# Whole four-stage hybrid block in raw Bass: RoPE attention, tree FFN, latent-KV attention, tree FFN, with manual semaphores

A Trainium2 kernel in raw Bass, reviewed for correctness before it was run.

## The reference

~~~python
import numpy as np
import jax
import jax.numpy as jnp
def _softmax(x, axis=-1):
    return jax.nn.softmax(x, axis=axis)
def _gelu(x):
    return jax.nn.gelu(x, approximate=True)
def _silu(x):
    return jax.nn.silu(x)
def _sigmoid(x):
    return jax.nn.sigmoid(x)
def _layernorm(x, axis=-1, eps=1e-05):
    m = jnp.mean(x, axis=axis, keepdims=True)
    v = jnp.var(x, axis=axis, keepdims=True)
    return (x - m) / jnp.sqrt(v + eps)
def _scatter_add(tgt, idx, src, axis=0):
    return tgt.at[idx].add(src)
def _segment_sum(src, seg, n):
    return jax.ops.segment_sum(src, seg, n)
kernel_name = 'mk_hybrid_d1_jaxref_r8_6236e2'
def setup_inputs(seed: int=0):
    np.random.seed(seed)
    _w = jnp.asarray
    def _L0_attn_a_setup():
        import jax, jax.numpy as jnp
        import numpy as np
        ROPE_THETA = 10000.0
        N_HEAD = 16
        def _rope(x, theta):
            T, D = (x.shape[-2], x.shape[-1])
            pos = jnp.arange(T, dtype=jnp.float32)
            inv_freq = 1.0 / theta ** (jnp.arange(0, D, 2, dtype=jnp.float32) / D)
            freqs = pos[:, None] * inv_freq[None, :]
            cos = jnp.cos(freqs).astype(x.dtype)[None, None]
            sin = jnp.sin(freqs).astype(x.dtype)[None, None]
            x_even = x[..., ::2]
            x_odd = x[..., 1::2]
            rot = jnp.stack((x_even * cos - x_odd * sin, x_even * sin + x_odd * cos), axis=-1)
            return rot.reshape(x.shape)
        key = jax.random.key(seed)
        ks = jax.random.split(key, 5)
        B, T, E = (4, 256, 128)
        s = 0.02
        return {'x': jax.random.normal(ks[0], (B, T, E), jnp.float32), 'Wqkv': jax.random.normal(ks[1], (E, 3 * E), jnp.float32) * s, 'bqkv': jax.random.normal(ks[2], (3 * E,), jnp.float32) * s, 'Wproj': jax.random.normal(ks[3], (E, E), jnp.float32) * s, 'bproj': jax.random.normal(ks[4], (E,), jnp.float32) * s}
    _L0_attn_a_in = _L0_attn_a_setup()
    def _L0_attn_b_setup():
        import jax, jax.numpy as jnp
        import numpy as np
        B, T, C = (64, 32, 128)
        N_HEAD, HEAD_SIZE, KV_RANK = (16, 64, 128)
        BLOCK_SIZE = 32
        key = jax.random.key(seed)
        ks = jax.random.split(key, 5)
        HD = N_HEAD * HEAD_SIZE
        def init(k, shape):
            fan_in = shape[0]
            bound = 1.0 / np.sqrt(fan_in)
            return jax.random.uniform(k, shape, jnp.float32, -bound, bound)
        return {'x': jax.random.normal(ks[0], (B, T, C), jnp.float32), 'w_kv_down': init(ks[1], (C, KV_RANK)), 'w_kv_up': init(ks[2], (KV_RANK, 2 * HD)), 'w_q': init(ks[3], (C, HD)), 'w_out': init(ks[4], (HD, C))}
    _L0_attn_b_in = _L0_attn_b_setup()
    def _L0_ffn_setup():
        import jax, jax.numpy as jnp
        import numpy as np
        DIM = 128
        DEPTH = 7
        PAR = 8
        N_NODES = 2 ** (DEPTH + 1) - 1
        WIDTH = PAR * N_NODES
        key = jax.random.key(seed)
        k1, k2, k3, k4 = jax.random.split(key, 4)
        init_k = float(np.sqrt(1.0 / DIM))
        init_k2 = float(np.sqrt(1.0 / ((DEPTH + 1) * PAR)))
        oldx = jax.random.normal(k1, (4, 256, DIM), dtype=jnp.float32)
        W_in = jax.random.uniform(k2, (WIDTH, DIM), jnp.float32, -init_k, init_k)
        b_in = jax.random.uniform(k3, (WIDTH,), jnp.float32, -init_k, init_k)
        W_out = jax.random.uniform(k4, (DIM, WIDTH), jnp.float32, -init_k2, init_k2)
        return {'oldx': oldx, 'W_in': W_in, 'b_in': b_in, 'W_out': W_out}
    _L0_ffn_in = _L0_ffn_setup()
    _d = {'L0_attn_a_x': _L0_attn_a_in['x'], 'L0_attn_a_Wqkv': _L0_attn_a_in['Wqkv'], 'L0_attn_a_bqkv': _L0_attn_a_in['bqkv'], 'L0_attn_a_Wproj': _L0_attn_a_in['Wproj'], 'L0_attn_a_bproj': _L0_attn_a_in['bproj'], 'L0_attn_b_w_kv_down': _L0_attn_b_in['w_kv_down'], 'L0_attn_b_w_kv_up': _L0_attn_b_in['w_kv_up'], 'L0_attn_b_w_q': _L0_attn_b_in['w_q'], 'L0_attn_b_w_out': _L0_attn_b_in['w_out'], 'L0_ffn_W_in': _L0_ffn_in['W_in'], 'L0_ffn_b_in': _L0_ffn_in['b_in'], 'L0_ffn_W_out': _L0_ffn_in['W_out']}
    _x0 = _d['L0_attn_a_x']
    _d['L0_attn_a_x'] = jax.random.normal(jax.random.fold_in(jax.random.key(seed), 1), (1, 2048, 128), dtype=_x0.dtype)
    del _x0
    return _d
def reference(L0_attn_a_x, L0_attn_a_Wqkv, L0_attn_a_bqkv, L0_attn_a_Wproj, L0_attn_a_bproj, L0_attn_b_w_kv_down, L0_attn_b_w_kv_up, L0_attn_b_w_q, L0_attn_b_w_out, L0_ffn_W_in, L0_ffn_b_in, L0_ffn_W_out):
    def _L0_attn_a_ref(x, Wqkv, bqkv, Wproj, bproj):
        import jax, jax.numpy as jnp
        import numpy as np
        ROPE_THETA = 10000.0
        N_HEAD = 16
        def _rope(x, theta):
            T, D = (x.shape[-2], x.shape[-1])
            pos = jnp.arange(T, dtype=jnp.float32)
            inv_freq = 1.0 / theta ** (jnp.arange(0, D, 2, dtype=jnp.float32) / D)
            freqs = pos[:, None] * inv_freq[None, :]
            cos = jnp.cos(freqs).astype(x.dtype)[None, None]
            sin = jnp.sin(freqs).astype(x.dtype)[None, None]
            x_even = x[..., ::2]
            x_odd = x[..., 1::2]
            rot = jnp.stack((x_even * cos - x_odd * sin, x_even * sin + x_odd * cos), axis=-1)
            return rot.reshape(x.shape)
        B, T, E = x.shape
        H = N_HEAD
        D = E // H
        qkv = x @ Wqkv + bqkv
        q, k, v = jnp.split(qkv, 3, axis=-1)
        q = q.reshape(B, T, H, D).transpose(0, 2, 1, 3)
        k = k.reshape(B, T, H, D).transpose(0, 2, 1, 3)
        v = v.reshape(B, T, H, D).transpose(0, 2, 1, 3)
        q = _rope(q, ROPE_THETA)
        k = _rope(k, ROPE_THETA)
        scores = jnp.einsum('bhqd,bhkd->bhqk', q, k) * D ** (-0.5)
        causal = jnp.tril(jnp.ones((T, T), dtype=bool))
        scores = jnp.where(causal[None, None], scores, -jnp.inf)
        weights = jax.nn.softmax(scores, axis=-1)
        out = jnp.einsum('bhqk,bhkd->bhqd', weights, v)
        out = out.transpose(0, 2, 1, 3).reshape(B, T, E)
        return out @ Wproj + bproj
    def _L0_attn_b_ref(x, w_kv_down, w_kv_up, w_q, w_out):
        import jax, jax.numpy as jnp
        import numpy as np
        B, T, C = (64, 32, 128)
        N_HEAD, HEAD_SIZE, KV_RANK = (16, 64, 128)
        BLOCK_SIZE = 32
        Bx, Tx, Cx = x.shape
        HD = N_HEAD * HEAD_SIZE
        latent_kv = x @ w_kv_down
        kv = latent_kv @ w_kv_up
        k, v = (kv[..., :HD], kv[..., HD:])
        k = k.reshape(Bx, Tx, N_HEAD, HEAD_SIZE)
        v = v.reshape(Bx, Tx, N_HEAD, HEAD_SIZE)
        q = (x @ w_q).reshape(Bx, Tx, N_HEAD, HEAD_SIZE)
        scale = HEAD_SIZE ** (-0.5)
        att = jnp.einsum('bqhd,bkhd->bhqk', q, k) * scale
        causal = jnp.tril(jnp.ones((Tx, Tx), dtype=bool))
        att = jnp.where(causal, att, -jnp.inf)
        att = jax.nn.softmax(att, axis=-1)
        y = jnp.einsum('bhqk,bkhd->bqhd', att, v)
        y = y.reshape(Bx, Tx, HD)
        return y @ w_out
    def _L0_ffn_ref(oldx, W_in, b_in, W_out):
        import jax, jax.numpy as jnp
        import numpy as np
        DIM = 128
        DEPTH = 7
        PAR = 8
        N_NODES = 2 ** (DEPTH + 1) - 1
        WIDTH = PAR * N_NODES
        x = oldx.reshape(-1, DIM)
        B = x.shape[0]
        logits = x @ W_in.T + b_in
        decisions = (logits > 0).astype(jnp.int32).reshape(B, PAR, N_NODES)
        acts = jax.nn.silu(logits).reshape(B, PAR, N_NODES)
        current = jnp.zeros((B, PAR), dtype=jnp.int32)
        dmap = jax.nn.one_hot(current, N_NODES, dtype=acts.dtype)
        for d in range(DEPTH):
            cur_platform = 2 ** d - 1
            next_platform = 2 ** (d + 1) - 1
            moves = jnp.take_along_axis(decisions, current[..., None], axis=2)[..., 0]
            current = (current - cur_platform) * 2 + moves + next_platform
            dmap = dmap + jax.nn.one_hot(current, N_NODES, dtype=acts.dtype)
        masked = acts * jax.lax.stop_gradient(dmap)
        out = masked.reshape(B, WIDTH) @ W_out.T
        return out.reshape(oldx.shape)
    x = L0_attn_a_x
    x = x + _L0_attn_a_ref(_layernorm(x, axis=-1), L0_attn_a_Wqkv, L0_attn_a_bqkv, L0_attn_a_Wproj, L0_attn_a_bproj)
    x = x + _L0_ffn_ref(_layernorm(x, axis=-1), L0_ffn_W_in, L0_ffn_b_in, L0_ffn_W_out)
    x = x + _L0_attn_b_ref(_layernorm(x, axis=-1), L0_attn_b_w_kv_down, L0_attn_b_w_kv_up, L0_attn_b_w_q, L0_attn_b_w_out)
    x = x + _L0_ffn_ref(_layernorm(x, axis=-1), L0_ffn_W_in, L0_ffn_b_in, L0_ffn_W_out)
    return x
_drawn_inputs = setup_inputs
def setup_inputs(seed=0):
    import zlib
    import numpy as np
    out = dict(_drawn_inputs(seed))
    spreads = {}
    factors = {'L0_attn_a_Wqkv': 3.117, 'L0_attn_b_w_q': 3.457}
    for name, (base, spread) in spreads.items():
        noise = np.random.default_rng([zlib.crc32(name.encode()), seed]).standard_normal(out[name].shape)
        drawn = base * np.exp(spread * noise) if base else spread * noise
        out[name] = jnp.asarray(drawn.astype(out[name].dtype))
    for name, factor in factors.items():
        out[name] = (out[name] * factor).astype(out[name].dtype)
    return out
~~~

## The kernel

A first version; none has passed the check yet.

The kernel keeps the 2048-token residual in SBUF and runs four layer-normed stages on it: 16-head RoPE attention, the binary-tree FFN, the latent-KV attention, and the tree FFN again. Each attention loops over heads in software-pipelined form. While one head's scores, exponentials and value products run, the next head's operands and row maxima are prepared, and the negated maximum enters the score matmul as extra contraction rows. Attention A splits q and k into three bf16 parts to get near-fp32 scores at bf16 cost, and the tree FFN turns routing into a count matmul compared with the number of right turns. Engines are ordered by counting semaphores, with initial credits standing for free buffers.

~~~python
from contextlib import ExitStack
import concourse.bass as bass
from concourse import mybir
F32 = mybir.dt.float32
BF16 = mybir.dt.bfloat16
ALU = mybir.AluOpType
ACT = mybir.ActivationFunctionType
AX = mybir.AxisListType
P = 128
T = 2048
E = 128
NT = T // P
C = 512
NC = T // C
TPC = C // P
H = 16
DA = E // H
DB = 64
EPS = 1e-5
NEG = -1e30
LOWEST = -3e38
TREES = 8
DEPTH = 7
PARTS = 3
UNITS = [(j, kt) for j in range(NC) for kt in range(TPC * (j + 1))]
PIECES = [(i, ch) for i in range(NT) for ch in range(i // TPC + 1)]
NU = len(UNITS)
NP = len(PIECES)
LAST_UNIT = {j: max(n for n, u in enumerate(UNITS) if u[0] == j) for j in range(NC)}
FIRST_MAX, END_MAX = 8, 36
TURN = 37
PV_LAG = 2
NPB = 4
def pieces_at(n):
    span = END_MAX - FIRST_MAX
    if not FIRST_MAX <= n < END_MAX:
        return range(0)
    return range((n - FIRST_MAX) * NP // span, (n + 1 - FIRST_MAX) * NP // span)
PAIRS = [(0, 0), (0, 1), (1, 0), (1, 1), (0, 2), (2, 0)]
class Arena:
    def __init__(self, whole):
        self.whole, self.at = whole, 0
    def take(self, words):
        a = self.whole[:, self.at:self.at + words]
        self.at += words
        return a
    def f32(self, *dims):
        n = 1
        for d in dims:
            n *= d
        return shaped(self.take(n), dims)
    def bf16(self, *dims):
        n = 1
        for d in dims:
            n *= d
        return shaped(self.take(n // 2).bitcast(BF16), dims)
def shaped(ap, dims):
    if len(dims) == 1:
        return ap
    if len(dims) == 2:
        return ap.rearrange("p (a b) -> p a b", b=dims[1])
    return ap.rearrange("p (a b c) -> p a b c", b=dims[1], c=dims[2])
class Chain:
    def __init__(self, eng, sem):
        self.eng, self.sem, self.n = eng, sem, 0
    def link(self, ins):
        ins.then_inc(self.sem, 1)
        self.n += 1
        self.eng.wait_ge(self.sem, self.n)
class Norm:
    def __init__(self, name, sem, g):
        self.g = g
        self.var_ready = sem(f"{name}_var_ready")
        self.std_ready = sem(f"{name}_std_ready")
        self.rows_ready = sem(f"{name}_rows_ready")
        self.turned = sem(f"{name}_turned")
        self.xT_ready = sem(f"{name}_xT_ready")
        self.own = sem(f"{name}_own")
    def vector(self, nc, dve):
        g, chain = self.g, Chain(dve, self.own)
        for t in range(NT):
            last = nc.vector.bn_stats(g.stats[:, t, :], g.x[:, t, :])
        chain.link(last)
        for t in range(NT):
            last = nc.vector.bn_aggr(g.mv[:, t, :], g.stats[:, t, :])
        chain.link(last)
        nc.vector.tensor_scalar(g.ve, g.mv[:, :, 1], EPS, None, ALU.add).then_inc(self.var_ready, 1)
        dve.wait_ge(self.std_ready, 1)
        chain.link(nc.vector.reciprocal(g.rstd, g.std))
        for c in range(NC):
            if c >= 2:
                dve.wait_ge(self.turned, c - 1)
            for t in range(TPC):
                n = TPC * c + t
                last = nc.vector.tensor_scalar(g.xn[:, c % 2, t * P:(t + 1) * P], g.x[:, n, :],
                                               g.mv[:, n, 0:1], g.rstd[:, n:n + 1],
                                               ALU.subtract, ALU.mult)
            last.then_inc(self.rows_ready, 1)
    def scalar(self, nc, act):
        g = self.g
        act.wait_ge(self.var_ready, 1)
        nc.scalar.activation(g.std, g.ve, ACT.Sqrt).then_inc(self.std_ready, 1)
        for c in range(NC):
            act.wait_ge(self.turned, c + 1)
            nc.scalar.activation(g.xnT[:, c * C:(c + 1) * C], g.bank[c % 2][:, :], ACT.Copy)\
                .then_inc(self.xT_ready, 1)
    def tensor(self, nc, pe):
        g = self.g
        for c in range(NC):
            pe.wait_ge(self.rows_ready, c + 1)
            if c >= 2:
                pe.wait_ge(self.xT_ready, c - 1)
            for t in range(TPC):
                last = nc.tensor.transpose(g.bank[c % 2][:, t * P:(t + 1) * P],
                                           g.xn[:, c % 2, t * P:(t + 1) * P], g.ident)
            last.then_inc(self.turned, 1)
class Attention:
    ROWS = None
    ST_CREDIT = 1
    def __init__(self, name, sem, g):
        self.g = g
        self.st_ready = sem(f"{name}_scores_ready")
        self.exp_done = sem(f"{name}_exp_done")
        self.pv_done = sem(f"{name}_pv_done")
        self.norm_done = sem(f"{name}_norm_done")
        self.mx_ready = sem(f"{name}_mx_ready")
        self.mx_done = sem(f"{name}_mx_done")
        self.negm_ready = sem(f"{name}_negm_ready")
        self.mt_ready = sem(f"{name}_mt_ready")
        self.mt_taken = sem(f"{name}_mt_taken")
        self.rows_in = sem(f"{name}_rows_in")
        self.own = sem(f"{name}_own")
        self.consts = sem(f"{name}_consts")
    def vector_credits(self, nc):
        nc.vector.sem_inc(self.norm_done, 2)
        nc.vector.sem_inc(self.mx_done, 2)
        nc.vector.sem_inc(self.mt_taken, 1)
    def vector_step(self, nc, dve, s, main, prep):
        g, D, b = self.g, self.D, self.parity(s)
        for n in range(NU):
            if prep:
                hp = s + 1
                for m in pieces_at(n):
                    i, ch = PIECES[m]
                    w = self.piece_width(m)
                    dve.wait_ge(self.mx_ready, hp * NP + m + 1)
                    nc.vector.tensor_reduce(g.mpart[:, i, ch:ch + 1], self.sm[m % 2][:, 0:w],
                                            axis=AX.X, op=ALU.max).then_inc(self.mx_done, 1)
                    if m == NP - 1:
                        dve.wait_ge(self.mx_done, hp * NP + NP + 2)
                        nc.vector.tensor_reduce(g.negm, g.mpart, axis=AX.X, op=ALU.max,
                                                negate=True).then_inc(self.negm_ready, 1)
                if n == TURN:
                    dve.wait_ge(self.mt_ready, hp + 1)
                    dve.wait_ge(self.rows_in, self.ROWS * (hp + 1))
                    self.take_rows(nc, dve, hp)
            if main and n >= PV_LAG:
                self.normalise(nc, dve, s, n - PV_LAG)
        if main:
            for n in range(NU - PV_LAG, NU):
                self.normalise(nc, dve, s, n)
    def normalise(self, nc, dve, s, n):
        g, D = self.g, self.D
        j = UNITS[n][0]
        if n != LAST_UNIT[j]:
            return
        pv = self.pv[j % 2]
        dve.wait_ge(self.pv_done, s * NU + n + 1 + NPB)
        dve.wait_ge(self.norm_done, s * NC + j + 1)
        nc.vector.reciprocal(g.rcp[:, j % 2, :], pv[:, :, D]).then_inc(self.own, 1)
        dve.wait_ge(self.own, self.own_count(s, j))
        nc.vector.tensor_tensor(self.att[:, TPC * j:TPC * (j + 1), bass.ds(s * D, D)], pv[:, :, 0:D],
                                g.rcp[:, j % 2, :].unsqueeze(2).to_broadcast([P, TPC, D]),
                                ALU.mult).then_inc(self.norm_done, 1)
    def own_count(self, s, j):
        return s * NC + j + 1
    def scalar_credits(self, nc):
        nc.scalar.sem_inc(self.exp_done, 2)
    def scalar_step(self, nc, act, s, main, prep):
        g, b = self.g, self.parity(s)
        for n, (j, kt) in enumerate(UNITS):
            off = max(0, kt - TPC * j) * P
            if main:
                act.wait_ge(self.st_ready, s * NU + n + 1 + self.ST_CREDIT)
                act.wait_ge(self.pv_done, s * NU + n + 1)
                nc.scalar.activation(g.pb[:, n % NPB, off:C], self.st[n % 2][:, off:C], ACT.Exp,
                                     scale=self.D ** -0.5).then_inc(self.exp_done, 1)
            if prep:
                self.scalar_prepare(nc, act, s, n)
    def tensor_credits(self, nc):
        nc.tensor.sem_inc(self.st_ready, self.ST_CREDIT)
        nc.tensor.sem_inc(self.pv_done, NPB)
    def piece_width(self, m):
        i, ch = PIECES[m]
        return min(C, (i + 1) * P - ch * C)
    def tensor_step(self, nc, pe, s, main, prep):
        g, b = self.g, self.parity(s)
        for n, (j, kt) in enumerate(UNITS):
            if main:
                if n == 0:
                    pe.wait_ge(self.rows_in, self.ROWS * (s + 2))
                off = max(0, kt - TPC * j) * P
                pe.wait_ge(self.exp_done, s * NU + n + 1)
                out = self.st[n % 2]
                mm = nc.tensor.matmul(out[:, off:C], self.k_main[b][:, kt * P:(kt + 1) * P],
                                      self.q_main[b][:, j * C + off:(j + 1) * C],
                                      start=True, stop=kt < TPC * j)
                if kt >= TPC * j:
                    mm = nc.tensor.matmul(out[:, off:off + P], g.identb, g.mask_kq,
                                          start=False, stop=True)
                mm.then_inc(self.st_ready, 1)
            if prep:
                hp = s + 1
                self.tensor_prepare(nc, pe, s, n)
                for m in pieces_at(n):
                    if m == 0:
                        self.wait_operands(pe, hp)
                    i, ch = PIECES[m]
                    w = self.piece_width(m)
                    pe.wait_ge(self.mx_done, hp * NP + m + 1)
                    out = self.sm[m % 2]
                    last = ch == i // TPC
                    mm = nc.tensor.matmul(out[:, 0:w], self.q_max[1 - b][:, i * P:(i + 1) * P],
                                          self.k_max[1 - b][:, ch * C:ch * C + w],
                                          start=True, stop=not last)
                    if last:
                        mm = nc.tensor.matmul(out[:, w - P:w], g.identb, g.mask_qk,
                                              start=False, stop=True)
                    mm.then_inc(self.mx_ready, 1)
                if n == TURN:
                    pe.wait_ge(self.negm_ready, hp + 1)
                    pe.wait_ge(self.mt_taken, hp + 1)
                    self.wait_turn_bank(pe, hp)
                    nc.tensor.transpose(self.aux[0][0:NT, 0:P], g.negm, g.ident)\
                        .then_inc(self.mt_ready, 1)
            if main and n >= PV_LAG:
                self.pv_unit(nc, pe, s, n - PV_LAG)
        if main:
            for n in range(NU - PV_LAG, NU):
                self.pv_unit(nc, pe, s, n)
    def pv_unit(self, nc, pe, s, n):
        g, b, D = self.g, self.parity(s), self.D
        j, kt = UNITS[n]
        if n == 0:
            self.wait_values(pe, s)
        if kt == 0:
            pe.wait_ge(self.norm_done, s * NC + j + 1)
        pe.wait_ge(self.exp_done, s * NU + n + 3)
        for ql in range(max(0, kt - TPC * j), TPC):
            mm = nc.tensor.matmul(self.pv[j % 2][:, ql, :], g.pb[:, n % NPB, ql * P:(ql + 1) * P],
                                  self.v[b][:, kt, :], start=kt == 0 and ql == 0,
                                  stop=kt == TPC * j + ql, skip_group_check=True)
        mm.then_inc(self.pv_done, 1)
    def parity(self, s):
        return self.par
    def run(self, eng, step):
        self.par = 1
        step(-1, False, True)
        with eng.Fori(0, H // 2 - 1) as u:
            for self.par in range(2):
                step(u * 2 + self.par, True, True)
        self.par = 0
        step(H - 2, True, True)
        self.par = 1
        step(H - 1, True, False)
class AttentionA(Attention):
    D = DA
    KM = len(PAIRS) * DA
    KB = KM + PARTS
    ROWS = 16 * PARTS
    STAGE = 16 * 2 * len(PAIRS)
    def __init__(self, name, sem, g, arena):
        super().__init__(name, sem, g)
        self.tables = arena.f32(2, T)
        self.split = [arena.bf16(PARTS, T) for _ in range(2)]
        self.stack = [[arena.bf16(T) for _ in range(2)] for _ in range(2)]
        self.vall = arena.f32(NT, E)
        self.att = arena.f32(NT, E)
        vb = arena.f32(2, NT, DA + 1)
        self.v = [vb[:, i, :, :] for i in range(2)]
        self.tmp = arena.f32(2, 3, C)
        self.res = arena.f32(2, 2, C)
        self.mrow = arena.f32(3, P)
        self.mparts = arena.bf16(PARTS, P)
        B = g.bank
        self.st, self.sm, self.aux = B[0:2], B[2:4], B[6:8]
        self.pv = [B[4 + i][:, 0:TPC * (DA + 1)].rearrange("p (t d) -> p t d", d=DA + 1) for i in range(2)]
        q, k = self.stack
        self.q_main, self.k_main = [a[0:self.KB] for a in q], [a[0:self.KB] for a in k]
        self.q_max, self.k_max = [a[0:self.KM] for a in q], [a[0:self.KM] for a in k]
        self.tables_in = sem(f"{name}_tables_in")
        self.proj_ready = sem(f"{name}_proj_ready")
        self.rope_done = sem(f"{name}_rope_done")
        self.vproj_ready = sem(f"{name}_vproj_ready")
        self.vproj_taken = sem(f"{name}_vproj_taken")
        self.staged = sem(f"{name}_staged")
        self.spilled = sem(f"{name}_spilled")
        self.v_ready = sem(f"{name}_v_ready")
        self.rope_own = sem(f"{name}_rope_own")
        self.row_own = sem(f"{name}_row_own")
    def tensor_project(self, nc, pe, ln):
        g = self.g
        n = 0
        pe.wait_ge(ln.xT_ready, NC)
        for which in range(2):
            for c in range(NC):
                if n >= 2:
                    pe.wait_ge(self.rope_done, n - 1)
                for turned in range(2):
                    mm = nc.tensor.matmul(g.bank[2 * (n % 2) + turned][:, :],
                                          g.wa[:, 2 * which + turned, :], g.xnT[:, c * C:(c + 1) * C],
                                          start=True, stop=True)
                mm.then_inc(self.proj_ready, 1)
                n += 1
        for c in range(NC):
            if c >= 2:
                pe.wait_ge(self.vproj_taken, c - 1)
            for t in range(TPC):
                mm = nc.tensor.matmul(g.bank[4 + c % 2][:, t * E:(t + 1) * E],
                                      g.xnT[:, (c * TPC + t) * P:(c * TPC + t + 1) * P],
                                      g.wa[:, 4, :], start=True, stop=True)
            mm.then_inc(self.vproj_ready, 1)
    def vector_project(self, nc, dve):
        g, chain = self.g, Chain(dve, self.rope_own)
        for i in range(2):
            chain.link(nc.vector.memset(self.stack[1][i][32:self.KB, :], 1.0))
            chain.link(nc.vector.memset(self.v[i], 1.0))
        nc.vector.memset(g.mpart, LOWEST).then_inc(self.consts, 1)
        dve.wait_ge(self.consts, 1)
        dve.wait_ge(self.tables_in, 32)
        n = 0
        for which in range(2):
            for c in range(NC):
                cols = slice(c * C, (c + 1) * C)
                tmp, res = self.tmp[:, n % 2], self.res[:, n % 2]
                dve.wait_ge(self.proj_ready, n + 1)
                for turned in range(2):
                    ins = nc.vector.scalar_tensor_tensor(
                        out=tmp[:, turned, :], in0=g.bank[2 * (n % 2) + turned][:, :],
                        scalar=g.ba[:, 2 * which + turned:2 * which + turned + 1],
                        in1=self.tables[:, turned, cols], op0=ALU.add, op1=ALU.mult)
                chain.link(ins)
                ins = nc.vector.tensor_tensor(tmp[:, 2, :], tmp[:, 0, :], tmp[:, 1, :], ALU.add)
                chain.link(ins)
                sp = self.split[which]
                chain.link(nc.vector.tensor_copy(sp[:, 0, cols], tmp[:, 2, :]))
                chain.link(nc.vector.tensor_tensor(res[:, 0, :], tmp[:, 2, :], sp[:, 0, cols], ALU.subtract))
                chain.link(nc.vector.tensor_copy(sp[:, 1, cols], res[:, 0, :]))
                chain.link(nc.vector.tensor_tensor(res[:, 1, :], res[:, 0, :], sp[:, 1, cols], ALU.subtract))
                nc.vector.tensor_copy(sp[:, 2, cols], res[:, 1, :]).then_inc(self.rope_done, 1)
                dve.wait_ge(self.rope_done, n + 1)
                n += 1
        for c in range(NC):
            dve.wait_ge(self.vproj_ready, c + 1)
            nc.vector.tensor_tensor(
                self.vall[:, c * TPC:(c + 1) * TPC, :],
                g.bank[4 + c % 2][:, :].rearrange("p (t e) -> p t e", e=E),
                g.bv.unsqueeze(1).to_broadcast([P, TPC, E]), ALU.add).then_inc(self.vproj_taken, 1)
    def sync_spill(self, sp):
        for which in range(2):
            sp.wait_ge(self.rope_done, NC * (which + 1))
            for part in range(PARTS):
                sp.dma_start(self.spill[which, part], self.split[which][:, part, :]).then_inc(self.spilled, 16)
        sp.wait_ge(self.spilled, 16 * 2 * PARTS)
    def sync_stage(self, sp, s):
        hp, b = s + 1, 1 - self.par
        for which in range(2):
            for r, pair in enumerate(PAIRS):
                sp.dma_start(self.stack[which][b][r * DA:(r + 1) * DA, :],
                             self.spill[which, pair[which], bass.ds(hp * DA, DA), :])\
                    .then_inc(self.staged, 16)
    def sync_step(self, nc, sp, s, main, prep):
        if not prep:
            return
        hp = s + 1
        if main:
            sp.wait_ge(self.st_ready, s * NU + self.ST_CREDIT)
        self.sync_stage(sp, s)
        sp.wait_ge(self.mt_taken, hp + 2)
        b = 1 - self.par
        for r in range(PARTS):
            sp.dma_start(self.stack[0][b][self.KM + r:self.KM + r + 1, :].rearrange("p (t q) -> p t q", q=P),
                         self.mparts[0:NT, r, :]).then_inc(self.rows_in, 16)
    def scalar_prepare(self, nc, act, s, n):
        if n != 0:
            return
        hp, b = s + 1, 1 - self.par
        if isinstance(s, int) and s < 0:
            act.wait_ge(self.vproj_taken, NC)
            act.wait_ge(self.consts, 1)
        else:
            act.wait_ge(self.pv_done, s * NU + NPB)
        nc.scalar.activation(self.v[b][:, :, 0:DA], self.vall[:, :, bass.ds(hp * DA, DA)], ACT.Copy)\
            .then_inc(self.v_ready, 1)
    def tensor_prepare(self, nc, pe, s, n):
        pass
    def wait_operands(self, pe, hp):
        pe.wait_ge(self.staged, self.STAGE * (hp + 1))
    def wait_turn_bank(self, pe, hp):
        pass
    def wait_values(self, pe, s):
        pe.wait_ge(self.v_ready, s + 1)
    def take_rows(self, nc, dve, hp):
        m, mp = self.mrow[0:NT], self.mparts[0:NT]
        steps = [lambda: nc.vector.tensor_copy(m[:, 0, :], self.aux[0][0:NT, 0:P]),
                 lambda: nc.vector.tensor_copy(mp[:, 0, :], m[:, 0, :]),
                 lambda: nc.vector.tensor_tensor(m[:, 1, :], m[:, 0, :], mp[:, 0, :], ALU.subtract),
                 lambda: nc.vector.tensor_copy(mp[:, 1, :], m[:, 1, :]),
                 lambda: nc.vector.tensor_tensor(m[:, 2, :], m[:, 1, :], mp[:, 1, :], ALU.subtract)]
        for i, step in enumerate(steps):
            step().then_inc(self.row_own, 1)
            dve.wait_ge(self.row_own, hp * len(steps) + i + 1)
        nc.vector.tensor_copy(mp[:, 2, :], m[:, 2, :]).then_inc(self.mt_taken, 1)
class AttentionB(Attention):
    D = DB
    KM = DB
    KB = DB + 1
    ROWS = 16
    GROUPS = 3 * NC
    AT = list(range(8)) + [10, 14, 18, 22]
    def __init__(self, name, sem, g, arena):
        super().__init__(name, sem, g)
        self.att = arena.f32(NT, H * DB)
        self.latT = arena.f32(T)
        self.wh = arena.f32(2, 3, DB)
        vb = arena.f32(2, NT, DB + 1)
        self.v = [vb[:, i, :, :] for i in range(2)]
        self.mrow = arena.f32(P)
        self.reuse_from = arena.at
        q, k = ([arena.f32(T) for _ in range(2)] for _ in range(2))
        qb, kb = ([arena.bf16(T) for _ in range(2)] for _ in range(2))
        self.q, self.k = q, k
        B = g.bank
        self.st, self.sm, self.aux = B[0:2], B[2:4], B[6:8]
        self.pv = [B[4 + i][:, 0:TPC * (DB + 1)].rearrange("p (t d) -> p t d", d=DB + 1) for i in range(2)]
        self.q_main, self.k_main = [a[0:self.KB] for a in q], [a[0:self.KB] for a in k]
        self.q_max, self.k_max = [a[0:self.KM] for a in qb], [a[0:self.KM] for a in kb]
        self.lat_ready = sem(f"{name}_lat_ready")
        self.lat_taken = sem(f"{name}_lat_taken")
        self.wh_in = sem(f"{name}_wh_in")
        self.proj_ready = sem(f"{name}_proj_ready")
        self.proj_taken = sem(f"{name}_proj_taken")
    def tensor_project(self, nc, pe, ln):
        g = self.g
        pe.wait_ge(ln.xT_ready, NC)
        for c in range(NC):
            if c >= 2:
                pe.wait_ge(self.lat_taken, c - 1)
            nc.tensor.matmul(g.bank[c % 2][:, :], g.wdown, g.xnT[:, c * C:(c + 1) * C],
                             start=True, stop=True).then_inc(self.lat_ready, 1)
        pe.wait_ge(self.lat_taken, NC)
    def scalar_project(self, nc, act):
        g = self.g
        for c in range(NC):
            act.wait_ge(self.lat_ready, c + 1)
            nc.scalar.activation(self.latT[:, c * C:(c + 1) * C], g.bank[c % 2][:, :], ACT.Copy)\
                .then_inc(self.lat_taken, 1)
        act.wait_ge(self.consts, 1)
    def vector_project(self, nc, dve):
        for i in range(2):
            nc.vector.memset(self.k[i][DB:DB + 1, :], 1.0)
            nc.vector.memset(self.v[i], 1.0)
        nc.vector.memset(self.g.mpart, LOWEST).then_inc(self.consts, 1)
        dve.wait_ge(self.consts, 1)
    def scalar_credits(self, nc):
        super().scalar_credits(nc)
        nc.scalar.sem_inc(self.proj_taken, 2)
    def sync_credits(self, nc):
        pass
    def sync_weights(self, sp, hp, b):
        g = self.g
        sp.dma_start(self.wh[:, b, 0, :], g.w_q[:, bass.ds(hp * DB, DB)]).then_inc(self.wh_in, 16)
        sp.dma_start(self.wh[:, b, 1, :], g.w_up[:, bass.ds(hp * DB, DB)]).then_inc(self.wh_in, 16)
        sp.dma_start(self.wh[:, b, 2, :], g.w_up[:, bass.ds(hp * DB + H * DB, DB)]).then_inc(self.wh_in, 16)
    def sync_step(self, nc, sp, s, main, prep):
        if not prep:
            return
        hp, b = s + 1, 1 - self.par
        if main:
            sp.wait_ge(self.st_ready, s * NU + self.ST_CREDIT)
        self.sync_weights(sp, hp, b)
        sp.wait_ge(self.mt_taken, hp + 2)
        sp.dma_start(self.q[b][DB:DB + 1, :].rearrange("p (t q) -> p t q", q=P),
                     self.mrow[0:NT, :]).then_inc(self.rows_in, 16)
    def tensor_prepare(self, nc, pe, s, n):
        if n not in self.AT:
            return
        g, hp, b = self.g, s + 1, 1 - self.par
        k = self.AT.index(n)
        which, c = divmod(k, NC)
        out = self.aux[k % 2]
        if k == 0:
            pe.wait_ge(self.wh_in, 48 * (hp + 1))
            pe.wait_ge(self.mt_taken, hp + 1)
        pe.wait_ge(self.proj_taken, hp * self.GROUPS + k + 1)
        if which < 2:
            mm = nc.tensor.matmul(out[0:DB, :], self.wh[:, b, which, :],
                                  (g.xnT, self.latT)[which][:, c * C:(c + 1) * C], start=True, stop=True)
        else:
            for t in range(TPC):
                mm = nc.tensor.matmul(out[:, t * DB:(t + 1) * DB],
                                      self.latT[:, (c * TPC + t) * P:(c * TPC + t + 1) * P],
                                      self.wh[:, b, 2, :], start=True, stop=True)
        mm.then_inc(self.proj_ready, 1)
    def scalar_prepare(self, nc, act, s, n):
        if n not in self.AT:
            return
        hp, b = s + 1, 1 - self.par
        k = self.AT.index(n)
        which, c = divmod(k, NC)
        bank = self.aux[k % 2]
        act.wait_ge(self.proj_ready, hp * self.GROUPS + k + 1)
        if which < 2:
            cols = slice(c * C, (c + 1) * C)
            nc.scalar.activation((self.q, self.k)[which][b][0:DB, cols], bank[0:DB, :], ACT.Copy)
            nc.scalar.activation((self.q_max, self.k_max)[which][b][:, cols], bank[0:DB, :], ACT.Copy)\
                .then_inc(self.proj_taken, 1)
        else:
            nc.scalar.activation(self.v[b][:, c * TPC:(c + 1) * TPC, 0:DB],
                                 bank[:, 0:TPC * DB].rearrange("p (t d) -> p t d", d=DB), ACT.Copy)\
                .then_inc(self.proj_taken, 1)
    def wait_operands(self, pe, hp):
        pe.wait_ge(self.proj_taken, hp * self.GROUPS + 2 * NC + 2)
    def wait_turn_bank(self, pe, hp):
        pe.wait_ge(self.proj_taken, (hp + 1) * self.GROUPS + 2)
    def wait_values(self, pe, s):
        pe.wait_ge(self.proj_taken, (s + 1) * self.GROUPS + 2)
    def take_rows(self, nc, dve, hp):
        nc.vector.tensor_copy(self.mrow[0:NT, :], self.aux[0][0:NT, 0:P]).then_inc(self.mt_taken, 1)
class OutProj:
    def __init__(self, name, sem, g, arena, KT, att, w, bias, done, done_at):
        self.g, self.KT, self.att, self.w, self.bias = g, KT, att, w, bias
        self.done, self.done_at = done, done_at
        self.rows = arena.f32(2, KT * P)
        self.cols = arena.f32(2, KT * P)
        self.staged = sem(f"{name}_staged")
        self.turned = sem(f"{name}_turned")
        self.taken = sem(f"{name}_taken")
        self.y_ready = sem(f"{name}_y_ready")
        self.added = sem(f"{name}_added")
        self.bias_own = sem(f"{name}_bias_own")
        B = g.bank
        self.tb = [B[0:2], B[2:4]]
        self.yb = B[4:6]
    def run(self, eng, first, second):
        first(0, 0)
        with eng.Fori(0, NT // 2 - 1) as u:
            first(u * 2 + 1, 1)
            second(u * 2, 0)
            first(u * 2 + 2, 0)
            second(u * 2 + 1, 1)
        first(NT - 1, 1)
        second(NT - 2, 0)
        second(NT - 1, 1)
    def scalar(self, nc, act):
        nc.scalar.sem_inc(self.staged, 1)
        act.wait_ge(self.done, self.done_at)
        def stage(t, b):
            act.wait_ge(self.turned, t + 1)
            nc.scalar.activation(self.rows[:, b, :], self.att[:, bass.ds(t, 1), :], ACT.Copy)\
                .then_inc(self.staged, 1)
        self.run(act, stage, lambda t, b: None)
    def tensor(self, nc, pe):
        nc.tensor.sem_inc(self.turned, 2)
        nc.tensor.sem_inc(self.y_ready, 2)
        def turn(t, b):
            pe.wait_ge(self.staged, t + 2)
            pe.wait_ge(self.taken, t + 1)
            for k in range(self.KT):
                mm = nc.tensor.transpose(self.tb[b][k // TPC][:, k % TPC * P:(k % TPC + 1) * P],
                                         self.rows[:, b, k * P:(k + 1) * P], self.g.ident)
            mm.then_inc(self.turned, 1)
        def product(t, b):
            pe.wait_ge(self.taken, t + 3)
            pe.wait_ge(self.added, t + 1)
            for k in range(self.KT):
                mm = nc.tensor.matmul(self.yb[b][:, 0:E], self.cols[:, b, k * P:(k + 1) * P],
                                      self.w[:, k, :], start=k == 0, stop=k == self.KT - 1)
            mm.then_inc(self.y_ready, 1)
        self.run(pe, turn, product)
    def vector(self, nc, dve):
        g = self.g
        nc.vector.sem_inc(self.taken, 2)
        nc.vector.sem_inc(self.added, 2)
        def take(t, b):
            dve.wait_ge(self.turned, t + 3)
            dve.wait_ge(self.y_ready, t + 1)
            halves = range(0, self.KT, TPC)
            for k in halves:
                w = min(self.KT - k, TPC) * P
                ins = nc.vector.tensor_copy(self.cols[:, b, k * P:k * P + w], self.tb[b][k // TPC][:, 0:w])
            ins.then_inc(self.taken, 1)
        def add(t, b):
            dve.wait_ge(self.y_ready, t + 3)
            if self.bias is not None:
                nc.vector.tensor_tensor(g.x[:, bass.ds(t, 1), :], g.x[:, bass.ds(t, 1), :],
                                        self.bias.unsqueeze(1), ALU.add).then_inc(self.bias_own, 1)
                dve.wait_ge(self.bias_own, t + 1)
            nc.vector.tensor_tensor(g.x[:, bass.ds(t, 1), :], self.yb[b][:, 0:E].unsqueeze(1),
                                    g.x[:, bass.ds(t, 1), :], ALU.add).then_inc(self.added, 1)
        self.run(dve, take, add)
        dve.wait_ge(self.added, NT + 2)
class TreeFFN:
    def __init__(self, name, sem, g, arena):
        self.g = g
        self.act = arena.f32(2, 2, C)
        self.msk = arena.f32(2, 2, C)
        self.dec = arena.bf16(2, C)
        B = g.bank
        self.lg = [B[0:2], B[2:4]]
        self.cnt = B[4:6]
        self.y = B[6]
        self.lg_ready = sem(f"{name}_lg_ready")
        self.silu_done = sem(f"{name}_silu_done")
        self.dec_done = sem(f"{name}_dec_done")
        self.cnt_ready = sem(f"{name}_cnt_ready")
        self.mask_done = sem(f"{name}_mask_done")
        self.out_done = sem(f"{name}_out_done")
        self.added = sem(f"{name}_added")
    def tensor(self, nc, pe, ln):
        g = self.g
        nc.tensor.sem_inc(self.cnt_ready, 4)
        nc.tensor.sem_inc(self.out_done, 2)
        pe.wait_ge(ln.xT_ready, NC)
        with pe.Fori(0, NC) as c:
            for p in range(TREES + 2):
                if p < TREES:
                    G = c * TREES + p
                    pe.wait_ge(self.silu_done, G * 2 + 2)
                    pe.wait_ge(self.dec_done, G + 1)
                    for leaf in range(2):
                        nc.tensor.matmul(self.lg[p % 2][leaf][:, :], g.win[:, 2 * p + leaf, :],
                                         g.xnT[:, bass.ds(c * C, C)], start=True, stop=True)\
                            .then_inc(self.lg_ready, 1)
                if 1 <= p <= TREES:
                    G = c * TREES + p - 1
                    pe.wait_ge(self.dec_done, G + 3)
                    pe.wait_ge(self.mask_done, G * 2 + 4)
                    for leaf in range(2):
                        nc.tensor.matmul(self.cnt[leaf][:, :], g.anc[:, leaf, :],
                                         self.dec[:, (p - 1) % 2, :], start=True, stop=True)\
                            .then_inc(self.cnt_ready, 1)
                if p >= 2:
                    r = p - 2
                    G = c * TREES + r
                    if r == 0:
                        pe.wait_ge(self.added, c + 1)
                    pe.wait_ge(self.mask_done, G * 2 + 6)
                    for leaf in range(2):
                        for t in range(TPC):
                            mm = nc.tensor.matmul(
                                self.y[:, t * E:(t + 1) * E], self.msk[:, r % 2, leaf, t * P:(t + 1) * P],
                                g.wout[:, 2 * r + leaf, :], start=r == 0 and leaf == 0 and t == 0,
                                stop=r == TREES - 1 and leaf == 1, skip_group_check=True)
                    mm.then_inc(self.out_done, 1)
    def scalar(self, nc, act):
        g = self.g
        nc.scalar.sem_inc(self.silu_done, 4)
        with act.Fori(0, NC) as c:
            for p in range(TREES):
                G = c * TREES + p
                act.wait_ge(self.mask_done, G * 2 + 2)
                for leaf in range(2):
                    act.wait_ge(self.lg_ready, G * 2 + leaf + 1)
                    nc.scalar.activation(self.act[:, p % 2, leaf, :], self.lg[p % 2][leaf][:, :], ACT.Silu,
                                         bias=g.bin[:, 2 * p + leaf:2 * p + leaf + 1])\
                        .then_inc(self.silu_done, 1)
    def vector(self, nc, dve):
        g = self.g
        nc.vector.sem_inc(self.dec_done, 2)
        nc.vector.sem_inc(self.mask_done, 4)
        nc.vector.sem_inc(self.added, 1)
        with dve.Fori(0, NC) as c:
            for p in range(TREES + 1):
                if p < TREES:
                    G = c * TREES + p
                    dve.wait_ge(self.silu_done, G * 2 + 5)
                    dve.wait_ge(self.cnt_ready, G * 2 + 2)
                    nc.vector.tensor_scalar(self.dec[:, p % 2, :], self.lg[p % 2][0][:, :],
                                            g.bin[:, 2 * p:2 * p + 1], 0.0, ALU.add, ALU.is_gt)\
                        .then_inc(self.dec_done, 1)
                if p >= 1:
                    q = p - 1
                    G = c * TREES + q
                    dve.wait_ge(self.silu_done, G * 2 + 6)
                    dve.wait_ge(self.out_done, G + 1)
                    for leaf in range(2):
                        dve.wait_ge(self.cnt_ready, G * 2 + 5 + leaf)
                        nc.vector.scalar_tensor_tensor(
                            out=self.msk[:, q % 2, leaf, :], in0=self.cnt[leaf][:, :],
                            scalar=g.nright[:, leaf:leaf + 1], in1=self.act[:, q % 2, leaf, :],
                            op0=ALU.is_equal, op1=ALU.mult).then_inc(self.mask_done, 1)
            dve.wait_ge(self.out_done, c * TREES + TREES + 2)
            nc.vector.tensor_tensor(g.x[:, bass.ds(c * TPC, TPC), :],
                                    self.y[:, :].rearrange("p (t e) -> p t e", e=E),
                                    g.x[:, bass.ds(c * TPC, TPC), :], ALU.add).then_inc(self.added, 1)
        dve.wait_ge(self.added, NC + 1)
class Shared:
    pass
def hybrid_kernel(nc, t, out):
    with ExitStack() as ctx:
        def sb(name, shape, dt):
            return ctx.enter_context(nc.sbuf_tensor(name, shape, dt))
        def sem(name):
            return ctx.enter_context(nc.semaphore(name))
        g = Shared()
        g.bank = [ctx.enter_context(nc.psum_tensor(f"bank{i}", [P, C], F32)) for i in range(8)]
        g.w_q, g.w_up = t["w_q"], t["w_up"]
        x = sb("x", [P, NT, E], F32)
        xnT = sb("xnT", [P, T], F32)
        win = sb("win", [P, 2 * TREES, P], F32)
        wout = sb("wout", [P, 2 * TREES, E], F32)
        wob = sb("wob", [P, H * DB // P, E], F32)
        wa = sb("wa", [P, 5, E], F32)
        wdown = sb("wdown", [P, P], F32)
        wproj = sb("wproj", [P, 1, E], F32)
        ba = sb("ba", [P, 4], F32)
        bv = sb("bv", [P, E], F32)
        bproj = sb("bproj", [P, E], F32)
        bin_ = sb("bin", [P, 2 * TREES], F32)
        ident = sb("ident", [P, P], F32)
        identb = sb("identb", [P, P], BF16)
        masks = sb("masks", [P, 2, P], BF16)
        anc = sb("anc", [P, 2, P], BF16)
        nright = sb("nright", [P, 2], F32)
        stats = sb("stats", [P, NT, 6], F32)
        mv = sb("mv", [P, NT, 2], F32)
        ve = sb("ve", [P, NT], F32)
        std = sb("std", [P, NT], F32)
        rstd = sb("rstd", [P, NT], F32)
        mpart = sb("mpart", [P, NT, NC], F32)
        negm = sb("negm", [P, NT], F32)
        rcp = sb("rcp", [P, 2, TPC], F32)
        words = H * DB * NT + T + 2 * 3 * DB + 2 * NT * (DB + 1) + P + 4 * T + 2 * T
        arena_t = sb("arena", [P, words], F32)
        pb = sb("pb", [P, NPB, C], F32)
        g.x, g.xnT, g.win, g.wout, g.wa, g.wdown = x, xnT, win, wout, wa, wdown[:, :]
        g.ba, g.bv, g.bin = ba, bv[:, :], bin_
        g.ident, g.identb, g.mask_kq, g.mask_qk = ident[:, :], identb[:, :], masks[:, 0, :], masks[:, 1, :]
        g.anc, g.nright, g.stats, g.mv = anc, nright, stats, mv
        g.ve, g.std, g.rstd = ve[:, :], std[:, :], rstd[:, :]
        g.mpart, g.negm, g.rcp, g.pb = mpart[:, :, :], negm[:, :], rcp, pb
        g.x_in = sem("x_in")
        g.w_in = sem("w_in")
        g.stored = sem("stored")
        loads = [(ident[:, :], t["ident"]), (wa[:, :, :], t["wa"]), (ba[:, :], t["ba"]), (bv[:, :], t["bv"]),
                 (identb[:, :], t["identb"]), (masks[:, :, :], t["masks"]),
                 (wproj[:, 0, :], t["wproj"]), (bproj[:, :], t["bproj"]),
                 (win[:, :, :], t["win"]), (wout[:, :, :], t["wout"]), (bin_[:, :], t["bin"]),
                 (anc[:, :, :], t["anc"]), (nright[:, :], t["nright"]),
                 (wdown[:, :], t["w_down"]), (wob[:, :, :], t["w_out"])]
        g.W_ALL = 16 * len(loads)
        spill = nc.dram_tensor("qk_parts", (2, PARTS, E, T), BF16, kind="Internal").ap()
        def arena():
            return Arena(arena_t)
        ln = [Norm(f"ln{i}", sem, g) for i in range(4)]
        area = arena()
        att_a = AttentionA("a", sem, g, area)
        att_a.spill = spill
        proj_a = OutProj("pa", sem, g, area, 1, att_a.att, wproj, bproj[:, :],
                         att_a.norm_done, H * NC + 2)
        ffn_area = arena()
        ffn = []
        for i in range(2):
            ffn_area.at = area.at if i == 0 else 0
            ffn.append(TreeFFN(f"f{i}", sem, g, ffn_area))
        area = arena()
        att_b = AttentionB("b", sem, g, area)
        area.at = att_b.reuse_from
        proj_b = OutProj("pb", sem, g, area, H * DB // P, att_b.att, wob, None,
                         att_b.norm_done, H * NC + 2)
        xn = sb("xn", [P, 2, C], F32)
        g.xn = xn
        block = ctx.enter_context(nc.Block())
        @block.sync
        def _(sp):
            sp.dma_start(x[:, :, :], t["x"][0].rearrange("(t p) e -> p t e", p=P)).then_inc(g.x_in, 16)
            for dst, src in loads:
                sp.dma_start(dst, src).then_inc(g.w_in, 16)
            sp.dma_start(att_a.tables[:, 0, :], t["cos"]).then_inc(att_a.tables_in, 16)
            sp.dma_start(att_a.tables[:, 1, :], t["sin"]).then_inc(att_a.tables_in, 16)
            sp.sem_inc(att_a.rows_in, att_a.ROWS)
            att_a.sync_spill(sp)
            sp.wait_ge(att_a.consts, 1)
            att_a.run(sp, lambda *a: att_a.sync_step(nc, sp, *a))
            sp.sem_inc(att_b.rows_in, att_b.ROWS)
            sp.wait_ge(att_b.consts, 1)
            att_b.run(sp, lambda *a: att_b.sync_step(nc, sp, *a))
            sp.wait_ge(ffn[1].added, NC + 1)
            sp.dma_start(out[0].rearrange("(t p) e -> p t e", p=P), x[:, :, :]).then_inc(g.stored, 16)
            sp.wait_ge(g.stored, 16)
        @block.vector
        def _(dve):
            dve.wait_ge(g.x_in, 16)
            ln[0].vector(nc, dve)
            dve.wait_ge(g.w_in, g.W_ALL)
            att_a.vector_credits(nc)
            att_a.vector_project(nc, dve)
            att_a.run(dve, lambda *a: att_a.vector_step(nc, dve, *a))
            proj_a.vector(nc, dve)
            ln[1].vector(nc, dve)
            ffn[0].vector(nc, dve)
            ln[2].vector(nc, dve)
            att_b.vector_credits(nc)
            att_b.vector_project(nc, dve)
            att_b.run(dve, lambda *a: att_b.vector_step(nc, dve, *a))
            proj_b.vector(nc, dve)
            ln[3].vector(nc, dve)
            ffn[1].vector(nc, dve)
        @block.scalar
        def _(act):
            ln[0].scalar(nc, act)
            att_a.scalar_credits(nc)
            att_a.run(act, lambda *a: att_a.scalar_step(nc, act, *a))
            proj_a.scalar(nc, act)
            ln[1].scalar(nc, act)
            ffn[0].scalar(nc, act)
            ln[2].scalar(nc, act)
            att_b.scalar_credits(nc)
            att_b.scalar_project(nc, act)
            att_b.run(act, lambda *a: att_b.scalar_step(nc, act, *a))
            proj_b.scalar(nc, act)
            ln[3].scalar(nc, act)
            ffn[1].scalar(nc, act)
        @block.tensor
        def _(pe):
            pe.wait_ge(g.w_in, g.W_ALL)
            ln[0].tensor(nc, pe)
            att_a.tensor_credits(nc)
            att_a.tensor_project(nc, pe, ln[0])
            att_a.run(pe, lambda *a: att_a.tensor_step(nc, pe, *a))
            proj_a.tensor(nc, pe)
            ln[1].tensor(nc, pe)
            ffn[0].tensor(nc, pe, ln[1])
            ln[2].tensor(nc, pe)
            att_b.tensor_credits(nc)
            att_b.tensor_project(nc, pe, ln[2])
            att_b.run(pe, lambda *a: att_b.tensor_step(nc, pe, *a))
            proj_b.tensor(nc, pe)
            ln[3].tensor(nc, pe)
            ffn[1].tensor(nc, pe, ln[3])
def rope_tables(np):
    pos = np.arange(T, dtype=np.float32)
    inv = (1.0 / np.float32(10000.0) ** (np.arange(0, DA, 2, dtype=np.float32) / np.float32(DA))).astype(np.float32)
    freqs = inv[:, None] * pos[None, :]
    cos = np.repeat(np.cos(freqs), 2, axis=0)
    sin = np.repeat(np.sin(freqs), 2, axis=0) * np.tile(np.array([-1.0, 1.0], np.float32), DA // 2)[:, None]
    return (np.ascontiguousarray(np.tile(a, (H, 1)).astype(np.float32)) for a in (cos, sin))
def tree_tables(np):
    inner = 2 ** DEPTH - 1
    anc = np.zeros((P, 2, P), np.float32)
    right = np.zeros((P, 2), np.float32)
    for node in range(2 * inner + 1):
        leaf, col = (0, node) if node < inner else (1, node - inner)
        at = node
        while at > 0:
            up, step = (at - 1) // 2, 1 if at % 2 == 0 else -1
            anc[up, leaf, col] = step
            right[col, leaf] += step == 1
            at = up
    return anc, right
def kernel(**inputs):
    import numpy as np
    import ml_dtypes
    import concourse.bacc as bacc
    from concourse.bass_utils import run_bass_kernel_spmd as run
    a = {k: np.asarray(v) for k, v in inputs.items()}
    inner, nodes = 2 ** DEPTH - 1, 2 ** (DEPTH + 1) - 1
    bf16 = ml_dtypes.bfloat16
    cos, sin = rope_tables(np)
    anc, right = tree_tables(np)
    turned = np.arange(E) ^ 1
    W, b = a["L0_attn_a_Wqkv"], a["L0_attn_a_bqkv"]
    wq, wk, wv = W[:, :E], W[:, E:2 * E], W[:, 2 * E:]
    bq, bk, bv = b[:E], b[E:2 * E], b[2 * E:]
    def by_tree(w):
        w = w.reshape(TREES, nodes, *w.shape[1:])
        full = np.zeros((P, TREES, 2) + w.shape[2:], w.dtype)
        full[:inner, :, 0] = np.swapaxes(w[:, :inner], 0, 1)
        full[:, :, 1] = np.swapaxes(w[:, inner:], 0, 1)
        return full.reshape((P, 2 * TREES) + w.shape[2:])
    rows = np.arange(P)
    masks = np.zeros((P, 2, P), np.float32)
    masks[:, 0][rows[:, None] > rows[None, :]] = NEG
    masks[:, 1][rows[None, :] > rows[:, None]] = NEG
    arrays = {
        "x": a["L0_attn_a_x"],
        "wa": np.stack([wq, wq[:, turned], wk, wk[:, turned], wv], axis=1),
        "ba": np.stack([bq, bq[turned], bk, bk[turned]], axis=1),
        "bv": np.broadcast_to(bv, (P, E)),
        "wproj": a["L0_attn_a_Wproj"],
        "bproj": np.broadcast_to(a["L0_attn_a_bproj"], (P, E)),
        "w_down": a["L0_attn_b_w_kv_down"],
        "w_up": a["L0_attn_b_w_kv_up"],
        "w_q": a["L0_attn_b_w_q"],
        "w_out": a["L0_attn_b_w_out"].reshape(H * DB // P, P, E).transpose(1, 0, 2),
        "win": by_tree(a["L0_ffn_W_in"]).transpose(2, 1, 0),
        "bin": by_tree(a["L0_ffn_b_in"]),
        "wout": by_tree(a["L0_ffn_W_out"].T),
        "ident": np.eye(P, dtype=np.float32),
        "identb": np.eye(P, dtype=np.float32).astype(bf16),
        "masks": masks.astype(bf16),
        "anc": anc.astype(bf16),
        "nright": right,
        "cos": cos,
        "sin": sin,
    }
    nc = bacc.Bacc("TRN2", target_bir_lowering=False, num_devices=1)
    arrays = {k: np.ascontiguousarray(v) for k, v in arrays.items()}
    aps = {k: nc.dram_tensor(f"in_{k}", v.shape, mybir.dt.from_np(v.dtype), kind="ExternalInput").ap()
           for k, v in arrays.items()}
    out = nc.dram_tensor("out", (1, T, E), F32, kind="ExternalOutput").ap()
    hybrid_kernel(nc, aps, out)
    r = run(nc, [{f"in_{k}": v for k, v in arrays.items()}], core_ids=[0])
    return r.results[0]["out"]
~~~

## The check

The check is the build for the chip, then a run in the instruction-level simulator with its race detector on. The run must end, and the outputs must be finite and agree with the reference within bounds. The ways it can end:

A. it passes
B. a data race: two accesses to the same memory (SBUF, PSUM or DRAM) that nothing orders, a PSUM bank conflict among them
C. a semaphore race: a wait that different increments can meet, or an increment or clear that is not ordered with a wait and can change what the wait sees
D. deadlock or hang: instructions wait on each other for ever, whether the build finds the cycle, the simulator stops, or the run times out
E. NaN or inf turns up in an output or on the way
F. wrong values: finite, but they differ from the reference by more than the check allows
G. a read of memory that was never written or still holds another tile's data, or an access out of bounds
H. the build refuses the kernel: no space, an operand or instruction that the hardware rules do not allow, or a check of the builder such as low-precision accumulation
I. the chip stops the program with an error

## The review, before the run

**Space.** The arena is 33312 words (133248 B). With the other tensors the total is about 189.9 kB per partition, under the roughly 208 KiB usable. A plus `proj_a` end at word 24928, and `ffn[0]` ends at 29536. B ends exactly at 33312. There are 8 PSUM banks and about 92 semaphores.

**Score ring.** `exp_done` has credit 2. PE waits for `s * NU + n + 1`, so the exp of unit n-2 has freed `st[n % 2]`. ACT waits `pv_done` at `s * NU + n + 1` with credit 4, so unit n-4 has freed `pb[n % NPB]`. NU=40 is divisible by 2 and 4, so slots line up across heads.

**Max pieces.** `pieces_at` covers all 40 pieces over n=8..35. `mx_done` with credit 2 frees `sm[m % 2]`. The final reduction waits `hp * NP + NP + 2`, which is all 40 reductions. `negm` cannot be overwritten early, because DVE waits `mt_ready` at TURN.

**Stack buffers in A.** SP waits `st_ready >= s * NU + 1`, so head s-1's scores are finished before its buffer is restaged. For s=0 the credit alone passes, and buffer 1 is unused then. `staged` is awaited at 192 per head, and the next batch is issued only after PE has consumed that total. `rows_in` is credit 48 plus 48 per head, and PE waits 48*(s+2). The memset of k rows 32..50 precedes staging through `consts`.

**PV banks.** `start=kt == 0 and ql == 0` clears the whole bank's bits, so the other `ql` slices overwrite first and then add. The Trainium skill's PSUM page allows one first flag per bank with disjoint columns. `norm_done` with credit 2 frees `pv[j % 2]`.

**B projections.** The 12 groups alternate banks 6 and 7. The transpose into bank 6 waits for all 12 via `wait_turn_bank`, and the next head's group 0 waits `mt_taken`. ACT's overwrite of q, k and v follows PE's earlier reads through `proj_ready`.

**Tree FFN.** `silu_done` at 2G+5 keeps DVE off `lg[..][0]` until ACT has read it. `cnt` is single-buffered and guarded by `mask_done` at 2G+4. `y` is guarded by `added`. The padded inner column gives silu(0)=0.

**Reuse between stages.** `proj_b.rows` and `cols` lie over B's q. ACT waits `norm_done` 66, which follows every score. `ffn[1]` lies over B's `att`, whose last reads precede ln3. ACT never waits `w_in`, but PE does before `lg_ready`, so `bin` is ordered.

**Same-engine reads after writes.** Rope, `take_rows`, the reciprocal before the multiply, and the in-place bias add each have their own wait.

**Deadlock.** At n=8 in B, PE needs ACT's group 7. That needs exp(7), which needs pv(3), issued at PE iteration 5. DVE's `normalise(n-2)` needs pv issued in PE iteration n, whose pieces need only reductions from iteration n-1. No cycle was found. OutProj and FFN close the same way.

**Numerics.** The six product pairs leave an error near 2^-24. B's bf16 maximum only shifts the softmax. The mask -1e30 underflows to 0. Tree decisions use fp32 logits, so a flip near zero is unlikely.

**Least trust.**
- `nc.scalar.activation(self.rows[:, b, :], self.att[:, bass.ds(t, 1), :], ACT.Copy)` writes [128, N] from [128, 1, N], while the neighbouring `tensor_tensor` calls take care to `unsqueeze(1)`. Element counts agree, so it works unless activation insists on equal rank.
- The row DMA pairs [1,16,128] with [16,128] in the same way.
- The mask matmul closes the accumulation group on 128 columns of a wider output, without `skip_group_check`. That is safe if groups are tracked per bank.
- `rows_in` mixes an engine credit with DMA increments. The credit is issued first, by the same queue, and every wait is a complete total.

The first two are builder questions; the ordering itself closes.

Chances: A 52%, B 9%, C 6%, D 6%, E 2%, F 6%, G 3%, H 14%, I 2%.

Forecast: A.

## The result

The version passed the check.

## Why

The version passed, so the ordering, the builder and the values all held in the simulator. No earlier try and no run with a line left out is shown. The slips below are therefore worked from the code and marked not run.

**SP running ahead into attention B.** SP's last useful step in attention A has s=14; head 15 is then still to run on PE. Next in SP's code come `sp.sem_inc(att_b.rows_in, att_b.ROWS)`, `sp.wait_ge(att_b.consts, 1)` and B's step with s=-1. With `main` false, that step issues `sync_weights` with no wait of its own.

Its buffer `wh[:, 0]` is arena words 18432–18623. A's `v[1]`, which head 15 reads, starts at word 18576. Only the `consts` wait separates them: DVE raises that count in B's `vector_project`, after `ffn[0]` and `ln[2]`. Without it, the third weight DMA would land on values still being read (not run).

**Score ring and probability ring.** `exp_done` starts at 2, and PE waits for `s * NU + n + 1`, so unit n-2 has left its score bank. `pv_done` starts at 4, and ACT waits for the same expression, so unit n-4 has left `pb[n % NPB]`. NU is 40, a multiple of 2 and of 4, so slots keep their place from head to head. One credit more on `exp_done` would let PE write a score bank still being read (not run). For `pb`, PE's own order also holds ACT back, since PE issues score n after the value products of unit n-3.

**DMA counts.** Several DMAs share `staged`, `rows_in` and `wh_in`, and every wait asks for a whole batch. For A's rows, DVE waits for `self.ROWS * (hp + 1)` in `vector_step` before it raises `mt_taken`. SP waits for `mt_taken` at `hp + 2` before it issues the next rows, so two heads' rows are never in flight together. For `staged`, SP's step with s=0 passes `st_ready` on the credit alone. The earlier step's wait on `mt_taken` is what shows that PE has met its wait for head 0's batch.

**PSUM accumulation.** Four value products share a bank. `start=kt == 0 and ql == 0` sets the first flag once, and the other three slices find their bits clear and overwrite. With `start=kt == 0`, each later slice would clear the earlier slices' bits. The products from kt=0 would then be lost wherever one of the first three slices has more key tiles to add (not run).

**Max pieces.** `pieces_at` gives at most two per unit and reaches 40 at n=35, before the transpose at n=37. The final reduction waits for `hp * NP + NP + 2`, which is all 40 partial maxima. Entries of `mpart` above the diagonal keep `LOWEST`.

**Unwritten columns.** On diagonal tiles ACT reads only `[:, off:C]`, and the value products start at `max(0, kt - TPC * j)`. No unwritten score or probability is read.

**Tree FFN.** DVE waits for `silu_done` at `G * 2 + 5`, which is credit 4 plus leaf 0 of this tree. The two engines therefore do not read that bank at once. The signed ancestor count equals `nright` only when every step of the path agrees. The padded inner column has zero weights and bias.

**Builder questions.** The [128, N] activation output from a [128, 1, N] input and the row DMA were both accepted.

The pass does not show the size of the margin to the bounds. It also does not show which waits are strictly needed.

## On a chip

The simulator pass leaves open whether any near-zero tree logit takes the other branch on a chip. It also says nothing of speed, and no run on a chip is shown.

## The review in hindsight

The forecast was right, and what decided it was turning each credit and wait into a total: `exp_done`, `pv_done`, `mx_done`, `rows_in` and the FFN counts. The deadlock trace at n=8 in B is sound: group 7 needs exp(7), which needs pv(3), which PE issued at iteration 5.

There is a real gap. "Reuse between stages" covers `proj_b` over B's q and `ffn[1]` over B's `att`, but not attention B over attention A. SP reaches the wait before B's weight loads while head 15 of A is still ahead on PE, and the words overlap. The line that closes this, `sp.wait_ge(att_b.consts, 1)` before B's run, is not cited; the review names `consts` only for A's memset.

The 14% on the builder was fair for two forms that the code alone could not settle. The pass settled both.

## What to carry to other kernels

Where one arena serves several stages, list for each queue the first write it can issue in the next stage, and find the wait that holds it back; a DMA queue with little to do may reach the next stage first. When several DMAs share a semaphore, wait for the whole batch and show that the next batch cannot start before this one has landed, since the Trainium skill's DMA page says an intermediate count does not tell which bytes have landed. For several accumulations open at once in one PSUM bank, check that the first flag is set only on the first matmul issued in each quadrant of the bank, and that their columns are disjoint.
